# A change to a kernel

A Trainium2 kernel in raw Bass. Each change is traced through the code before it is run; then its result is given, and at the end why.

## The reference

~~~python
import numpy as np
import jax
import jax.numpy as jnp
def _softmax(x, axis=-1):
    return jax.nn.softmax(x, axis=axis)
def _gelu(x):
    return jax.nn.gelu(x, approximate=True)
def _silu(x):
    return jax.nn.silu(x)
def _sigmoid(x):
    return jax.nn.sigmoid(x)
def _layernorm(x, axis=-1, eps=1e-05):
    m = jnp.mean(x, axis=axis, keepdims=True)
    v = jnp.var(x, axis=axis, keepdims=True)
    return (x - m) / jnp.sqrt(v + eps)
def _scatter_add(tgt, idx, src, axis=0):
    return tgt.at[idx].add(src)
def _segment_sum(src, seg, n):
    return jax.ops.segment_sum(src, seg, n)
kernel_name = 'mk_adj_resnorm_d1_adj_r2_442dab'
def setup_inputs(seed: int=0):
    np.random.seed(seed)
    _w = jnp.asarray
    def _rec_inputs():
        import jax
        import jax.numpy as jnp
        _gk = jax.random.key(seed)
        x = -9.806e-05 + 1 * jax.random.normal(jax.random.fold_in(_gk, 1), (4096, 128), jnp.float32)
        _a = jax.random.bernoulli(jax.random.fold_in(_gk, 2), 0.000976562, (4096, 4096))
        _a = jnp.logical_or(_a, jnp.swapaxes(_a, -1, -2))
        _a = jnp.logical_or(_a, jnp.eye(4096, dtype=bool))
        adj = _a.astype(jnp.int32)
        return (x, adj)
    x, adj = _rec_inputs()
    def _L0_gnn_setup():
        import jax, jax.numpy as jnp
        import numpy as np
        NEG_INF = -9000000000000000.0
        LEAKY_SLOPE = 0.2
        key = jax.random.key(seed)
        k1, k2, k3, k4 = jax.random.split(key, 4)
        N, dim = (2048, 128)
        hidden = jax.random.normal(k1, (N, dim), dtype=jnp.float32)
        adj = jax.random.randint(k2, (N, N), 0, 5)
        W = jax.random.normal(k3, (4, dim), dtype=jnp.float32) * (1.0 / np.sqrt(dim))
        b = jax.random.normal(k4, (4,), dtype=jnp.float32) * 0.01
        return {'hidden': hidden, 'adj': adj, 'W': W, 'b': b}
    _L0_gnn_all = _L0_gnn_setup()
    _L0_gnn_in = {k: v for k, v in _L0_gnn_all.items() if k in ('W', 'b')}
    del _L0_gnn_all
    return {'x': x, 'adj': adj, 'L0_gnn_W': _L0_gnn_in['W'], 'L0_gnn_b': _L0_gnn_in['b']}
def reference(x, adj, L0_gnn_W, L0_gnn_b):
    import jax
    import jax.numpy as jnp
    def _L0_gnn_ref(hidden, adj, W, b):
        import jax, jax.numpy as jnp
        import numpy as np
        NEG_INF = -9000000000000000.0
        LEAKY_SLOPE = 0.2
        hw = hidden[None, :, :] * W[:, None, :]
        e = jnp.einsum('knd,md->knm', hw, hidden) + b[:, None, None]
        e = jax.nn.leaky_relu(e, negative_slope=LEAKY_SLOPE)
        neg = jnp.asarray(NEG_INF, dtype=e.dtype)
        alpha = jnp.where(adj == 1, e[0], neg)
        alpha = jnp.where(adj == 2, e[1], alpha)
        alpha = jnp.where(adj == 3, e[2], alpha)
        alpha = jnp.where(adj == 4, e[3], alpha)
        alpha = jax.nn.softmax(alpha, axis=-1)
        return alpha @ hidden
    x = _layernorm(x + _L0_gnn_ref(x, adj, L0_gnn_W, L0_gnn_b), axis=-1)
    return x
_drawn_inputs = setup_inputs
def setup_inputs(seed=0):
    import zlib
    import numpy as np
    out = dict(_drawn_inputs(seed))
    spreads = {}
    factors = {'L0_gnn_b': 50.318}
    for name, (base, spread) in spreads.items():
        noise = np.random.default_rng([zlib.crc32(name.encode()), seed]).standard_normal(out[name].shape)
        drawn = base * np.exp(spread * noise) if base else spread * noise
        out[name] = jnp.asarray(drawn.astype(out[name].dtype))
    for name, factor in factors.items():
        out[name] = (out[name] * factor).astype(out[name].dtype)
    return out
~~~

## The kernel

This version passes the check below. Parts that the changes do not touch are left out, as marked.

~~~python
import concourse.bass as bass
from concourse import mybir
from contextlib import ExitStack
P = 128
BANK = 512
SLOPE = 0.2
EPS = 1e-5
NEG = -9000000000000000.0
BIG = 2.0 ** 63
X_SCALE = 16.0
XW_SCALE = 64.0
PROB_SCALE = 4096.0
SCORE_SCALE = X_SCALE * XW_SCALE
KINK = 1.0 / SLOPE - 1.0
TINY_SUM = 1e-30
FLAG_SCORE = 1e15
FLAG_PART = 32768.0
UNITS = 8
TURNED = 2
UNITS_T = UNITS - TURNED
EXPS = UNITS_T // 2 + TURNED % 2
def graph_attention(nc, x_d, adj_d, w_d, b_d, out_d):
    f32, f16, bf16, i32 = mybir.dt.float32, mybir.dt.float16, mybir.dt.bfloat16, mybir.dt.int32
    ALU, ACT, AX = mybir.AluOpType, mybir.ActivationFunctionType, mybir.AxisListType
    N, D = x_d.shape
    HEADS = w_d.shape[0]
    TILES = N // P
    PAIRS = TILES // 2
    HALF = 2 * BANK
    QUARTERS = N // HALF
    BLOCKS = BANK // P
# ... lines 32 to 36 left out
    with ctx:
        def sb(name, shape, dt):
            return ctx.enter_context(nc.sbuf_tensor(name, shape, dt))
        def ps(name, shape, dt):
            return ctx.enter_context(nc.psum_tensor(name, shape, dt))
        def sem(name):
            return ctx.enter_context(nc.semaphore(name))
# ... lines 44 to 51 left out
        relu = sb("relu", [P, 2, HALF], f32)
        probs = sb("probs", [P, 2, N], f32)
        probT_hi = sb("probT_hi", [P, 4, BANK], f16)
        probT_lo = sb("probT_lo", [P, 4, BANK], f16)
        turn = sb("turn", [P, 2, 2 * TURNED * BANK], f16)
        turned = sb("turned", [P, 2, 2 * TURNED * BLOCKS, P], f16)
        ident = sb("ident", [P, P], f32)
        ident_mask = sb("ident_mask", [P, P], bf16)
# ... lines 60 to 63 left out
        kink_bias = sb("kink_bias", [P, 1], f32)
        chunk_max = sb("chunk_max", [P, 2, QUARTERS], f32)
        row_max = sb("row_max", [P, TILES], f32)
        max_part = sb("max_part", [P, 2], f32)
        max_kink = sb("max_kink", [P, 2], f32)
        shift = sb("shift", [P, 2], f32)
        part_sum = sb("part_sum", [P, 1], f32)
        started = sb("started", [P, 1], f32)
        inv_sum = sb("inv_sum", [P, 2], f32)
        y_hi = sb("y_hi", [P, 2, D], f32)
        y = sb("y", [P, 2, D], f32)
        stats = sb("stats", [P, 2, 6], f32)
        mean_var = sb("mean_var", [P, 2, 2], f32)
        var_eps = sb("var_eps", [P, 2], f32)
        rstd = sb("rstd", [P, 2], f32)
        warm = sb("warm", [P, 1], f32)
        minus_half = sb("minus_half", [P, 1], f32)
        normed = sb("normed", [P, 2, D], f32)
# ... lines 82 to 92 left out
        trans_ps = work_ps[:, 0:3, :]
# ... lines 94 to 115 left out
        masked_ready = sem("masked_ready")
        relu_ready = sem("relu_ready")
        leaky_ready = sem("leaky_ready")
        last_leaky_ready = sem("last_leaky_ready")
        max_part_ready = sem("max_part_ready")
        max_kink_ready = sem("max_kink_ready")
        shift_ready = sem("shift_ready")
        probs_ready = sem("probs_ready")
        turn_exp_ready = sem("turn_exp_ready")
        turned_in = [sem(f"turned_in{s}") for s in range(2)]
        transposed = sem("transposed")
        high_ready = sem("high_ready")
        low_ready = sem("low_ready")
# ... lines 129 to 135 left out
        eps_added = sem("eps_added")
        rstd_ready = sem("rstd_ready")
        norm_ready = sem("norm_ready")
        stored = [sem(f"stored{s}") for s in range(2)]
# ... lines 140 to 161 left out
        block = ctx.enter_context(nc.Block())
        def back(r, lag):
            return (r - lag) // UNITS, (r - lag) % UNITS
        def back_t(j, r, lag):
            for i in range(2):
                off, u = back(r, lag - 2 + i)
                if isinstance(j, int) and 2 * j + off == i:
                    return off, u
            off, u = back(r, lag)
            return (-2 * TILES, u) if first(2 * j + off, 2) else (off, u)
        def back_0(j, r, lag):
            off, u = back(r, lag - 2)
            if isinstance(j, int) and 2 * j + off == 0:
                return off, u
            off, u = back(r, lag)
            return (-2 * TILES, u) if first(2 * j + off) else (off, u)
        def bank(i, g):
            return (UNITS * i + g) % 3
        def wait_bank(eng, i, g):
            if first(i):
                eng.wait_ge(xT_split, 3 if g < 2 else 4)
                eng.wait_ge(xwT_split, 3 if g < 2 else 4)
            if UNITS * i + g >= 3:
                eng.wait_ge(low_ready, UNITS * i + g - 2)
        def probT_slot(i, g):
            return (UNITS_T * i + g - TURNED) % 4
        def wait_probT(eng, i, g):
            k = UNITS_T * i + g - TURNED - 4
            if k >= 0:
                t = k % UNITS_T
                eng.wait_ge(mixed, UNITS * (k // UNITS_T) + t + (2 if t == UNITS_T - 1 else 1))
        def is_last(tile):
            return isinstance(tile, int) and tile == TILES - 1
        def exists(tile):
            return not isinstance(tile, int) or 0 <= tile < TILES
        def first(tile, n=1):
            return isinstance(tile, int) and tile < n
        def over_pairs(eng, pair, peeled, drained=2):
            for j in range(peeled):
                pair(j)
# ... lines 202 to 205 left out
        def written_out(pair, drained=2):
            for j in range(PAIRS + drained):
                pair(j)
        def set_up_ps(c):
            return work_ps[:, 2 * (c % 2):2 * (c % 2) + 2, :].rearrange("p a b -> p (a b)")
        def settled(eng):
            eng.sem_inc(passed, 1)
        WARM_UP = 8
        KEEP_WARM = 4
        HEAD = 1
        HEAD_RELU_LAG = 2
        HEAD_MASKED_LAG = 3
        MASKED_LAG = 2
        RELU_LAG = 3
        EXP_LAG = 10
        LAST_LEAKY_LAG = 11
        T_LAG = 13
        TURN_EXP_LAG = T_LAG - 1
        HI_LAG = T_LAG
        LO_LAG = T_LAG + 1
        MIX_LAG = T_LAG + 2
        NORM_LAG = MIX_LAG + 22
        X_RANGE_AT = (5, 9, 13)
        RANGE_FLAGS_AT = (2, 4, 5, 6)
        FLAGS_AT = (6, 7, 8, 12, 13)
        @block.sync
        def _(sp):
            n = TILES // QUARTERS
            for c in range(QUARTERS):
                sp.dma_start(x[:, n * c:n * c + n, :], x_rows[:, n // 2 * c:n // 2 * c + n // 2, :, :]).then_inc(x_loaded[c], 16)
                if c == 1:
                    sp.dma_start(adj[:, 0, 0:N // 2], adj_rows[0, :, 0, 0:N // 2]).then_inc(adj_begun[0], 16)
            sp.dma_start(adj[:, 0, N // 2:N], adj_rows[0, :, 0, N // 2:N]).then_inc(adj_loaded[0], 16)
            sp.dma_start(adj[:, 1, 0:N // 2], adj_rows[1, :, 0, 0:N // 2]).then_inc(adj_begun[1], 16)
            sp.dma_start(adj[:, 1, N // 2:N], adj_rows[1, :, 0, N // 2:N]).then_inc(adj_loaded[1], 16)
            STORE_LAG = 6
            TURN_LAG = 3
            def pair(j):
                for s in range(2):
                    i = 2 * j + s
                    if exists(i) and not first(i, 2):
                        sp.wait_ge(mask_ready, QUARTERS * i - QUARTERS)
                        sp.dma_start(adj[:, s, :], adj_rows[s, :, bass.ds(j, 1), :]).then_inc(adj_loaded[s], 16)
                    k = i - STORE_LAG
                    if exists(k):
                        store(k, j - 3, s)
                    if exists(i - TURN_LAG):
                        turn_tile(i - TURN_LAG, 1 - s)
            def turn_tile(k, s):
                if not first(k, 2):
                    sp.wait_ge(mixed, UNITS * k - UNITS)
                    settled(sp)
                sp.wait_ge(low_ready, UNITS * k + TURNED)
                settled(sp)
                sp.dma_start_transpose(turned[:, s, :, :], turn[:, s, :]).then_inc(turned_in[s], 16)
            def store(k, a, s):
                sp.wait_ge(norm_ready, k + 1)
                settled(sp)
                sp.dma_start(out_rows[s, :, bass.ds(a, 1), :], normed[:, s, :]).then_inc(stored[s], 16)
            over_pairs(sp, pair, peeled=3, drained=3)
            sp.wait_ge(flag_ready, 1)
            general = sp.value_load(flag_word[0:1, 0:1], min_val=0, max_val=1)
            for s in range(2):
# ... lines 269 to 278 left out
        def _(pool):
# ... lines 280 to 288 left out
            def make_mask(i, s, c):
                cols = slice(HALF * c, HALF * c + HALF)
                if first(i, 2) and c < 2:
                    pool.wait_ge(adj_begun[s], 16)
                elif c == 0 or first(i, 2):
                    pool.wait_ge(adj_loaded[s], 8 * (i - s) + 16)
                if not first(i, 2):
                    pool.wait_ge(masked_ready, QUARTERS * i - 2 * QUARTERS + c + 1)
                settled(pool)
                nc.gpsimd.tensor_scalar(mask[:, s, cols], adj[:, s, cols], -1.0, BIG,
                                        ALU.add, ALU.mult).then_inc(mask_ready, 1)
            def leaky(i, s, c):
                width = HALF if c < QUARTERS - 1 else BANK
                part = probs[:, s, HALF * c:HALF * c + width]
                pool.wait_ge(relu_ready, QUARTERS * i + c + 1)
                nc.gpsimd.tensor_tensor(part, part, relu[:, c % 2, 0:width], ALU.add).then_inc(leaky_ready, 1)
            def deviation(i, s):
                pool.wait_ge(eps_added, i + 1)
                nc.gpsimd.tensor_tensor(rstd[:, s:s + 1], var_eps[:, s:s + 1], minus_half[:, :],
                                        ALU.pow).then_inc(rstd_ready, 1)
            for c in range(QUARTERS):
                make_mask(0, 0, c)
            def pair(j):
                for s in range(2):
                    i = 2 * j + s
                    for c in range(QUARTERS):
                        if exists(i) and not first(i, HEAD):
                            leaky(i, s, c)
                        if c == 1 and exists(i - 3):
                            deviation(i - 3, 1 - s)
                        if exists(i + 1):
                            make_mask(i + 1, 1 - s, c)
            for j in range(3):
                pair(j)
            with pool.Fori(3, PAIRS - 1) as j:
                pair(j)
            for j in range(PAIRS - 1, PAIRS + 1):
                pair(j)
            deviation(TILES - 1, 1)
            pool.wait_ge(flag_ready, 1)
            general = pool.value_load(flag_word[0:1, 0:1], min_val=0, max_val=1)
            with pool.If(general > 0):
                for s in range(2):
                    pool.wait_ge(stored[s], 16 * PAIRS)
                with pool.Fori(0, TILES) as t:
                    pool.wait_ge(g_var, t + 1)
                    settled(pool)
                    nc.gpsimd.tensor_scalar(var_eps[:, 0:1], mean_var[:, 0, 1:2], EPS, None,
# ... lines 337 to 347 left out
        def _(pe):
# ... lines 349 to 413 left out
                    nc.tensor.matmul(out, ident_mask[:, :], mask[:, 0, cols], start=False, stop=True)\
                        .then_inc(scores_ready, 1)
            def transposes(j, r):
                off, g = back_t(j, r, T_LAG)
                i = 2 * j + off
                if not exists(i) or g < TURNED:
                    return
                pe.wait_ge(probs_ready, EXPS * i + g // 2 - TURNED // 2 + 1)
                wait_bank(pe, i, g)
                for k in range(BLOCKS):
                    m = g * BANK + k * P
                    last = nc.tensor.transpose(trans_ps[:, bank(i, g), P * k:P * k + P], probs[:, off % 2, m:m + P],
                                               ident[:, :])
                last.then_inc(transposed, 1)
            def mix(j, r):
                off, g = back_t(j, r, MIX_LAG)
                i = 2 * j + off
                if exists(i) and g >= TURNED:
                    if g == TURNED and not first(i):
                        pe.wait_ge(y_ready, i)
                    mix_unit(i, g)
                    n = g - (UNITS - 3 if is_last(i) else UNITS - 2)
                    if 0 <= n < TURNED:
                        mix_turned(i, off % 2, n)
            def mix_block(m, hi, lo, begin, end):
                nc.tensor.matmul(mixed_ps[:, 0:2 * D + 1], hi, xparts[:, m, 0:2 * D + 1], start=begin,
                                 stop=False, skip_group_check=True)
                return nc.tensor.matmul(mixed_ps[:, D:2 * D + 1], lo, xparts[:, m, D:2 * D + 1], start=False,
                                        stop=end, skip_group_check=True)
# ... lines 443 to 454 left out
            def mix_turned(i, s, g):
                if g == 0:
                    pe.wait_ge(turned_in[s], 8 * (i - s) + 16)
                for k in range(BLOCKS):
                    m = g * BLOCKS + k
                    last = mix_block(m, turned[:, s, m, :], turned[:, s, TURNED * BLOCKS + m, :],
                                     False, not is_last(i) and m == TURNED * BLOCKS - 1)
                last.then_inc(mixed, 1)
            def pair(j):
                for r in range(2 * UNITS):
                    if isinstance(j, int) and j == 2 and r == 0:
                        pe.wait_ge(xwT_split, QUARTERS)
                    scores(j, r)
                    if isinstance(j, int) and j == 0 and r in (1, 3):
                        make_xT(2 + r // 2)
                    transposes(j, r)
                    if isinstance(j, int) and j == PAIRS and r == 10:
                        pe.wait_ge(flag_cleared, 1)
                        pe.wait_ge(flag_local, 1)
                        nc.tensor.transpose(score_ps[:, 0, 0:P], flag_wide[:, :], ident[:, :]).then_inc(flag_turned, 1)
                    mix(j, r)
# ... lines 476 to 511 left out
        def _(act):
# ... lines 513 to 545 left out
            def do_head_relu(j, r):
# ... lines 547 to 557 left out
                nc.scalar.activation(relu[:, c % 2, :], score_ps[:, c % 2, :], ACT.Relu,
                                     bias=relu_bias[:, :], scale=KINK).then_inc(relu_ready, 1)
            def do_relu(j, r):
                off, u = back(r, RELU_LAG)
                i = 2 * j + off
                if u % 2 or first(i, HEAD) or not exists(i):
                    return
                q = QUARTERS * i + u // 2
                c = u // 2
                act.wait_ge(masked_ready, q + 1)
                if c >= 2 or not first(i, HEAD + 1):
                    act.wait_ge(leaky_ready, QUARTERS * (i - HEAD) + c - 1)
                if c == 1 and not first(i, HEAD + 1):
                    act.wait_ge(last_leaky_ready, i - HEAD)
                nc.scalar.activation(relu[:, c % 2, :], probs[:, off % 2, HALF * c:HALF * c + HALF], ACT.Relu,
                                     bias=relu_bias[:, :], scale=KINK).then_inc(relu_ready, 1)
            def do_exp(j, r):
                off, u = back(r, EXP_LAG)
                i = 2 * j + off
                if u % 2 or not exists(i):
                    return
                if first(i):
                    if u == 0:
                        exp_chunk(i, off % 2, 0)
                    if u < UNITS - 2:
                        exp_chunk(i, off % 2, u // 2 + 1)
                else:
                    exp_chunk(i, off % 2, u // 2)
            def wait_leaky(i, c):
                act.wait_ge(shift_ready, i + 1)
                if first(i, HEAD):
                    act.wait_ge(masked_ready, QUARTERS * i + c + 1)
                else:
                    act.wait_ge(leaky_ready, QUARTERS * (i - HEAD) + c + 1)
                    if c == QUARTERS - 1:
                        act.wait_ge(last_leaky_ready, i - HEAD + 1)
            def exp_chunk(i, s, c):
                cols = slice(max(HALF * c, TURNED * BANK), HALF * c + HALF)
                if cols.start >= cols.stop:
                    return
                wait_leaky(i, c)
                part = probs[:, s, cols]
                nc.scalar.activation(part, part, ACT.Exp, bias=shift[:, s:s + 1],
                                     scale=1.0 / SCORE_SCALE).then_inc(probs_ready, 1)
            def do_turn_exp(j, r):
                off, g = back_t(j, r, TURN_EXP_LAG)
                i = 2 * j + off
                if g >= TURNED or not exists(i):
                    return
                s = off % 2
                wait_leaky(i, 0)
                wait_bank(act, i, g)
                nc.scalar.activation(trans_ps[:, bank(i, g), :], probs[:, s, g * BANK:g * BANK + BANK], ACT.Exp,
                                     bias=shift[:, s:s + 1], scale=1.0 / SCORE_SCALE).then_inc(turn_exp_ready, 1)
            def do_high(j, r):
                off, g = back_t(j, r, HI_LAG)
                i = 2 * j + off
                if not exists(i):
                    return
                s = off % 2
                if g < TURNED:
                    act.wait_ge(turn_exp_ready, TURNED * i + g + 1)
                    if not first(i, 2):
                        act.wait_ge(turned_in[s], 8 * (i - s))
                    out = turn[:, s, g * BANK:g * BANK + BANK]
                else:
                    act.wait_ge(transposed, UNITS_T * i + g - TURNED + 1)
                    wait_probT(act, i, g)
                    out = probT_hi[:, probT_slot(i, g), :]
                nc.scalar.activation(out, trans_ps[:, bank(i, g), :], ACT.Copy,
                                     scale=PROB_SCALE).then_inc(high_ready, 1)
            def pair(j):
                for r in range(2 * UNITS):
                    do_head_relu(j, r)
                    do_turn_exp(j, r)
                    do_high(j, r)
                    do_relu(j, r)
                    do_exp(j, r)
                    if isinstance(j, int) and j == 0 and r == 9:
                        xwT_high(2)
                        xwT_high(3)
                    if isinstance(j, int) and j == 0 and r in (3, 5):
                        xT_high(2 + r // 4)
                    if isinstance(j, int) and j == 0 and r == 7:
                        x_high(3)
# ... lines 643 to 661 left out
        def _(dve):
# ... lines 663 to 665 left out
            def split_xT(c):
                cols = slice(HALF * c, HALF * c + HALF)
                dve.wait_ge(xT_hi_ready, c + 1)
                nc.vector.scalar_tensor_tensor(out=xT_lo[:, cols], in0=set_up_ps(c), scalar=X_SCALE,
                                               in1=xT_hi[:, cols], op0=ALU.mult, op1=ALU.subtract)\
                    .then_inc(xT_split, 1)
# ... lines 672 to 678 left out
            def do_x_low(c):
                rows = slice(TILES // QUARTERS * c, TILES // QUARTERS * (c + 1))
                dve.wait_ge(xparts_hi, c + 1)
                nc.vector.scalar_tensor_tensor(out=xparts[:, rows, 0:D], in0=x[:, rows, :], scalar=X_SCALE,
                                               in1=xparts[:, rows, D:2 * D], op0=ALU.mult, op1=ALU.subtract)\
                    .then_inc(xparts_ready, 1)
# ... lines 685 to 699 left out
            nc.vector.tensor_scalar(relu_bias[:, :], b_all[:, 0:1], KINK * SLOPE * SCORE_SCALE, None,
                                    ALU.mult).then_inc(bias_ready, 1)
            do_x_low(1)
            split_xwT(0)
            split_xT(1)
            do_x_low(2)
            split_xwT(1)
            def do_low(j, r):
                off, g = back_t(j, r, LO_LAG)
                i = 2 * j + off
                if not exists(i):
                    return
                dve.wait_ge(high_ready, UNITS * i + g + 1)
                s = off % 2
                if g < TURNED:
                    if not first(i, 2):
                        dve.wait_ge(turned_in[s], 8 * (i - s))
                    hi = turn[:, s, g * BANK:g * BANK + BANK]
                    lo = turn[:, s, (TURNED + g) * BANK:(TURNED + g) * BANK + BANK]
                else:
                    wait_probT(dve, i, g)
                    hi, lo = probT_hi[:, probT_slot(i, g), :], probT_lo[:, probT_slot(i, g), :]
                nc.vector.scalar_tensor_tensor(out=lo, in0=trans_ps[:, bank(i, g), :], scalar=PROB_SCALE,
                                               in1=hi, op0=ALU.mult, op1=ALU.subtract).then_inc(low_ready, 1)
            def max_of(i, s, c):
                return chunk_max[:, s, c:c + 1] if c < QUARTERS - 1 else row_max[:, bass.ds(i, 1)]
# ... lines 726 to 767 left out
                    in1=mask[:, s, HALF * c:HALF * c + HALF],
                    scale=1.0, scalar=chunk_max[:, s, c - 1:c] if c else -3e38, op0=ALU.add, op1=ALU.max,
                    accum_out=max_of(i, s, c)).then_inc(masked_ready, 1)
            def do_last_leaky(j, r):
                off, u = back(r, LAST_LEAKY_LAG)
                i = 2 * j + off
                if u or first(i, HEAD) or not exists(i):
                    return
                dve.wait_ge(relu_ready, QUARTERS * i + QUARTERS)
                part = probs[:, off % 2, N - BANK:N]
                nc.vector.tensor_tensor(part, part, relu[:, 1, BANK:HALF], ALU.add).then_inc(last_leaky_ready, 1)
            def do_max(j, r, step):
                off, u = back(r, MASKED_LAG + (6, 7)[step])
                i = 2 * j + off
                if u or first(i, HEAD) or not exists(i):
                    return
                s = off % 2
                m = row_max[:, bass.ds(i, 1)]
                if step == 0:
                    dve.wait_ge(masked_ready, QUARTERS * i + QUARTERS)
                    if first(i, HEAD + 1):
                        dve.wait_ge(bias_ready, 3)
                    nc.vector.tensor_scalar(max_part[:, s:s + 1], m, -1.0 / SCORE_SCALE, None,
                                            ALU.mult).then_inc(max_part_ready, 1)
                    nc.vector.tensor_scalar(max_kink[:, s:s + 1], m, -KINK / SCORE_SCALE, kink_bias[:, :],
                                            ALU.mult, ALU.add).then_inc(max_kink_ready, 1)
                else:
                    dve.wait_ge(max_part_ready, i - HEAD + 1)
                    dve.wait_ge(max_kink_ready, i - HEAD + 1)
                    nc.vector.tensor_scalar(shift[:, s:s + 1], max_kink[:, s:s + 1], 0.0, max_part[:, s:s + 1],
                                            ALU.min, ALU.add).then_inc(shift_ready, 1)
            def do_tail(j, r, step):
                off, u = back_0(j, r, MIX_LAG + (8, 8, 8, 10, 10, 11)[step])
                i = 2 * j + off
                if u or not exists(i):
                    return
                s = off % 2
                if step == 0:
                    dve.wait_ge(mixed, UNITS * i + UNITS)
                    nc.vector.reciprocal(inv_sum[:, s:s + 1], mixed_ps[:, 2 * D:2 * D + 1]).then_inc(inv_ready, 1)
                elif step == 1:
                    dve.wait_ge(inv_ready, i + 1)
                    nc.vector.scalar_tensor_tensor(out=y_hi[:, s, :], in0=mixed_ps[:, D:2 * D],
                                                   scalar=inv_sum[:, s:s + 1],
                                                   in1=x[:, bass.ds(i, 1), :].rearrange("p a d -> p (a d)"),
                                                   op0=ALU.mult, op1=ALU.add).then_inc(y_hi_ready, 1)
                elif step == 2:
                    dve.wait_ge(y_hi_ready, i + 1)
                    if not first(i, 2):
                        dve.wait_ge(norm_ready, i - 1)
                    nc.vector.scalar_tensor_tensor(out=y[:, s, :], in0=mixed_ps[:, 0:D],
                                                   scalar=inv_sum[:, s:s + 1], in1=y_hi[:, s, :],
                                                   op0=ALU.mult, op1=ALU.add).then_inc(y_ready, 1)
                elif step == 3:
                    dve.wait_ge(y_ready, i + 1)
                    nc.vector.bn_stats(stats[:, s, :], y[:, s, :]).then_inc(stats_ready, 1)
                elif step == 4:
                    dve.wait_ge(stats_ready, i + 1)
                    settled(dve)
                    nc.vector.bn_aggr(mean_var[:, s, :], stats[:, s, :]).then_inc(var_ready, 1)
                else:
                    dve.wait_ge(var_ready, i + 1)
                    nc.vector.tensor_scalar(var_eps[:, s:s + 1], mean_var[:, s, 1:2], EPS, None,
                                            ALU.add).then_inc(eps_added, 1)
            def do_norm(j, r):
                for i, slot in ((TILES - 2, -2), (2 * j + back(r, NORM_LAG)[0], 0)):
                    off, u = back(r, NORM_LAG + slot)
                    if u or 2 * j + off != i or not exists(i) or (slot == 0 and i == TILES - 2):
                        continue
                    s = i % 2
                    dve.wait_ge(rstd_ready, i + 1)
                    if not first(i, 2):
                        dve.wait_ge(stored[s], 8 * (i - s))
                    nc.vector.tensor_scalar(normed[:, s, :], y[:, s, :], mean_var[:, s, 0:1], rstd[:, s:s + 1],
                                            ALU.subtract, ALU.mult).then_inc(norm_ready, 1)
            def do_range_flags(step):
                n = QUARTERS
                if step == 0:
                    nc.vector.tensor_scalar(w_limit[:, 0:1], w_scaled[:, :], 1.0 / FLAG_PART, None,
                                            ALU.mult).then_inc(flag_step, 1)
                    dve.wait_ge(flag_step, n + 1)
                    nc.vector.tensor_scalar(flag_scaled[:, 0:n], flag_parts[:, 0:n], X_SCALE / FLAG_PART, None,
                                            ALU.mult).then_inc(flag_step, 1)
                elif step == 1:
                    dve.wait_ge(flag_step, n + 2)
# ... lines 853 to 883 left out
            def pair(j):
                for r in range(2 * UNITS):
                    do_tail(j, r, 0)
                    do_head_masked(j, r)
                    do_low(j, r)
                    do_tail(j, r, 1)
                    do_tail(j, r, 2)
                    do_tail(j, r, 3)
                    do_norm(j, r)
                    do_masked(j, r)
                    do_tail(j, r, 5)
                    do_max(j, r, 1)
                    do_tail(j, r, 4)
                    do_last_leaky(j, r)
                    if isinstance(j, int) and j == 0 and r in (4, 6):
                        split_xT(r // 2)
                    if isinstance(j, int) and j == 0 and r == 8:
                        do_x_low(3)
                    if isinstance(j, int) and j == 0 and r == 11:
                        split_xwT(3)
                    if isinstance(j, int) and j == 1 and r in X_RANGE_AT:
                        do_range_flag(1 + X_RANGE_AT.index(r))
                    if isinstance(j, int) and j == PAIRS and r in RANGE_FLAGS_AT:
                        do_range_flags(RANGE_FLAGS_AT.index(r))
                    if isinstance(j, int) and j == PAIRS and r in FLAGS_AT:
                        do_flags(FLAGS_AT.index(r))
                    do_max(j, r, 0)
                    do_head_max(j, r)
                    if isinstance(j, int) and j == 0 and r == 9:
                        split_xwT(2)
# ... lines 914 to 916 left out
            with dve.If(general > 0):
                dve.wait_ge(norm_ready, TILES)
                STEPS = HEADS + UNITS * (4 + 3 * HEADS) + 4
                with dve.Fori(0, TILES) as t:
# ... lines 921 to 966 left out
                    STEPS_USED = done
                assert STEPS_USED == HEADS + UNITS * (4 + 3 * HEADS) + 4, STEPS_USED
            dve.nop()
_INS = ["x", "adj", "L0_gnn_W", "L0_gnn_b"]
def kernel(**inputs):
# ... lines 972 to 977 left out
    for name in _INS:
        a = np.ascontiguousarray(inputs[name])
        arrays[f"in_{name}"] = a
        args.append(nc.dram_tensor(f"in_{name}", a.shape, mb.dt.from_np(a.dtype), kind="ExternalInput").ap())
    out = nc.dram_tensor("out", inputs["x"].shape, mb.dt.float32, kind="ExternalOutput").ap()
# ... lines 983 to 985 left out
~~~

## The check

Each version is built for the chip and then run in the instruction-level simulator with its race detector on. The run must end, and the outputs must be finite and agree with the reference within bounds. A version can fail by a data race, a semaphore race, a deadlock, NaN or inf, wrong values, a read of memory that it has not written, or a refusal by the build. The simulator fills memory that was never written with NaN and refuses most reads of bytes that still belong to an earlier tile. The race detector takes semaphore waits and drains, with what follows from them, as order. Queue order serves between TensorE's matmuls and transposes, except in the row-tile case below; on another engine it does not order a compute instruction's write after an earlier compute instruction's read, whatever the distance. It also counts as data races, when nothing orders them, two engines on one PSUM bank and 32-partition quadrant, reads included; two matmuls from different row tiles of one tiling mode into one bank and quadrant; and two Pool instructions in which different Q7 cores both read or both write the same 16 partitions, the cores being counted from each operand's start partition. A wait on an engine's compute instruction covers its earlier compute instructions. Most reads of SBUF or PSUM bytes last written under another tensor's name are refused, padding included.

## Change 1, to the kernel above

~~~diff
--- before.py
+++ after.py
@@ -16,7 +16,8 @@
 FLAG_SCORE = 1e15
 FLAG_PART = 32768.0
 UNITS = 8
-TURNED = 2
+TURNED = 3
+PEAKED = 2
 UNITS_T = UNITS - TURNED
 EXPS = UNITS_T // 2 + TURNED % 2
 def graph_attention(nc, x_d, adj_d, w_d, b_d, out_d):
@@ -53,7 +54,8 @@
         probs = sb("probs", [P, 2, N], f32)
         probT_hi = sb("probT_hi", [P, 4, BANK], f16)
         probT_lo = sb("probT_lo", [P, 4, BANK], f16)
-        turn = sb("turn", [P, 2, 2 * TURNED * BANK], f16)
+        turn = sb("turn", [P, 2 * TURNED * BANK], f16)
+        flat = sb("flat", [P, PEAKED * BANK], f32)
         turned = sb("turned", [P, 2, 2 * TURNED * BLOCKS, P], f16)
         ident = sb("ident", [P, P], f32)
         ident_mask = sb("ident_mask", [P, P], bf16)
@@ -67,6 +69,8 @@
         max_part = sb("max_part", [P, 2], f32)
         max_kink = sb("max_kink", [P, 2], f32)
         shift = sb("shift", [P, 2], f32)
+        steep = sb("steep", [P, 2], f32)
+        neg_mean = sb("neg_mean", [P, 2], f32)
         part_sum = sb("part_sum", [P, 1], f32)
         started = sb("started", [P, 1], f32)
         inv_sum = sb("inv_sum", [P, 2], f32)
@@ -116,12 +120,14 @@
         masked_ready = sem("masked_ready")
         relu_ready = sem("relu_ready")
         leaky_ready = sem("leaky_ready")
-        last_leaky_ready = sem("last_leaky_ready")
         max_part_ready = sem("max_part_ready")
         max_kink_ready = sem("max_kink_ready")
         shift_ready = sem("shift_ready")
         probs_ready = sem("probs_ready")
         turn_exp_ready = sem("turn_exp_ready")
+        steep_ready = sem("steep_ready")
+        flat_ready = sem("flat_ready")
+        larger_ready = sem("larger_ready")
         turned_in = [sem(f"turned_in{s}") for s in range(2)]
         transposed = sem("transposed")
         high_ready = sem("high_ready")
@@ -162,13 +168,6 @@
         block = ctx.enter_context(nc.Block())
         def back(r, lag):
             return (r - lag) // UNITS, (r - lag) % UNITS
-        def back_t(j, r, lag):
-            for i in range(2):
-                off, u = back(r, lag - 2 + i)
-                if isinstance(j, int) and 2 * j + off == i:
-                    return off, u
-            off, u = back(r, lag)
-            return (-2 * TILES, u) if first(2 * j + off, 2) else (off, u)
         def back_0(j, r, lag):
             off, u = back(r, lag - 2)
             if isinstance(j, int) and 2 * j + off == 0:
@@ -190,6 +189,15 @@
             if k >= 0:
                 t = k % UNITS_T
                 eng.wait_ge(mixed, UNITS * (k // UNITS_T) + t + (2 if t == UNITS_T - 1 else 1))
+        def due(j, r, lag, lag_0=None):
+            t = 2 * UNITS * j + r
+            if lag_0 is not None and t == lag_0:
+                return 0
+            i, u = divmod(t - lag, UNITS)
+            return i if u == 0 and 0 <= i < TILES and (lag_0 is None or i > 0) else None
+        def turn_free(eng, i):
+            if not first(i):
+                eng.wait_ge(turned_in[(i - 1) % 2], 16 * ((i - 1) // 2 + 1))
         def is_last(tile):
             return isinstance(tile, int) and tile == TILES - 1
         def exists(tile):
@@ -218,13 +226,13 @@
         MASKED_LAG = 2
         RELU_LAG = 3
         EXP_LAG = 10
-        LAST_LEAKY_LAG = 11
         T_LAG = 13
+        PEAK_EXP_LAG = EXP_LAG + 1
+        LARGER_LAG = PEAK_EXP_LAG + 1
         TURN_EXP_LAG = T_LAG - 1
         HI_LAG = T_LAG
         LO_LAG = T_LAG + 1
         MIX_LAG = T_LAG + 2
-        NORM_LAG = MIX_LAG + 22
         X_RANGE_AT = (5, 9, 13)
         RANGE_FLAGS_AT = (2, 4, 5, 6)
         FLAGS_AT = (6, 7, 8, 12, 13)
@@ -238,7 +246,7 @@
             sp.dma_start(adj[:, 0, N // 2:N], adj_rows[0, :, 0, N // 2:N]).then_inc(adj_loaded[0], 16)
             sp.dma_start(adj[:, 1, 0:N // 2], adj_rows[1, :, 0, 0:N // 2]).then_inc(adj_begun[1], 16)
             sp.dma_start(adj[:, 1, N // 2:N], adj_rows[1, :, 0, N // 2:N]).then_inc(adj_loaded[1], 16)
-            STORE_LAG = 6
+            STORE_LAG = 5
             TURN_LAG = 3
             def pair(j):
                 for s in range(2):
@@ -248,7 +256,7 @@
                         sp.dma_start(adj[:, s, :], adj_rows[s, :, bass.ds(j, 1), :]).then_inc(adj_loaded[s], 16)
                     k = i - STORE_LAG
                     if exists(k):
-                        store(k, j - 3, s)
+                        store(k, j - 3 + s, 1 - s)
                     if exists(i - TURN_LAG):
                         turn_tile(i - TURN_LAG, 1 - s)
             def turn_tile(k, s):
@@ -257,7 +265,7 @@
                     settled(sp)
                 sp.wait_ge(low_ready, UNITS * k + TURNED)
                 settled(sp)
-                sp.dma_start_transpose(turned[:, s, :, :], turn[:, s, :]).then_inc(turned_in[s], 16)
+                sp.dma_start_transpose(turned[:, s, :, :], turn[:, :]).then_inc(turned_in[s], 16)
             def store(k, a, s):
                 sp.wait_ge(norm_ready, k + 1)
                 settled(sp)
@@ -298,26 +306,34 @@
                 nc.gpsimd.tensor_scalar(mask[:, s, cols], adj[:, s, cols], -1.0, BIG,
                                         ALU.add, ALU.mult).then_inc(mask_ready, 1)
             def leaky(i, s, c):
-                width = HALF if c < QUARTERS - 1 else BANK
-                part = probs[:, s, HALF * c:HALF * c + width]
-                pool.wait_ge(relu_ready, QUARTERS * i + c + 1)
-                nc.gpsimd.tensor_tensor(part, part, relu[:, c % 2, 0:width], ALU.add).then_inc(leaky_ready, 1)
+                part = probs[:, s, HALF * c:HALF * c + HALF]
+                pool.wait_ge(relu_ready, QUARTERS * HEAD + (QUARTERS - 1) * (i - HEAD) + c)
+                nc.gpsimd.tensor_tensor(part, part, relu[:, c % 2, :], ALU.add).then_inc(leaky_ready, 1)
             def deviation(i, s):
-                pool.wait_ge(eps_added, i + 1)
+                pool.wait_ge(eps_added, 2 * i + 2)
                 nc.gpsimd.tensor_tensor(rstd[:, s:s + 1], var_eps[:, s:s + 1], minus_half[:, :],
                                         ALU.pow).then_inc(rstd_ready, 1)
+            def normalise(i, s):
+                pool.wait_ge(rstd_ready, i + 1)
+                if not first(i, 2):
+                    pool.wait_ge(stored[s], 8 * (i - s))
+                settled(pool)
+                nc.gpsimd.tensor_scalar(normed[:, s, :], y[:, s, :], neg_mean[:, s:s + 1], rstd[:, s:s + 1],
+                                        ALU.add, ALU.mult).then_inc(norm_ready, 1)
             for c in range(QUARTERS):
                 make_mask(0, 0, c)
             def pair(j):
                 for s in range(2):
                     i = 2 * j + s
                     for c in range(QUARTERS):
-                        if exists(i) and not first(i, HEAD):
+                        if exists(i) and not first(i, HEAD) and c > 0:
                             leaky(i, s, c)
                         if c == 1 and exists(i - 3):
                             deviation(i - 3, 1 - s)
                         if exists(i + 1):
                             make_mask(i + 1, 1 - s, c)
+                        if c == 1 and exists(i - 3):
+                            normalise(i - 3, 1 - s)
             for j in range(3):
                 pair(j)
             with pool.Fori(3, PAIRS - 1) as j:
@@ -325,6 +341,7 @@
             for j in range(PAIRS - 1, PAIRS + 1):
                 pair(j)
             deviation(TILES - 1, 1)
+            normalise(TILES - 1, 1)
             pool.wait_ge(flag_ready, 1)
             general = pool.value_load(flag_word[0:1, 0:1], min_val=0, max_val=1)
             with pool.If(general > 0):
@@ -414,7 +431,7 @@
                     nc.tensor.matmul(out, ident_mask[:, :], mask[:, 0, cols], start=False, stop=True)\
                         .then_inc(scores_ready, 1)
             def transposes(j, r):
-                off, g = back_t(j, r, T_LAG)
+                off, g = back_0(j, r, T_LAG)
                 i = 2 * j + off
                 if not exists(i) or g < TURNED:
                     return
@@ -426,15 +443,19 @@
                                                ident[:, :])
                 last.then_inc(transposed, 1)
             def mix(j, r):
-                off, g = back_t(j, r, MIX_LAG)
+                off, g = back_0(j, r, MIX_LAG)
                 i = 2 * j + off
                 if exists(i) and g >= TURNED:
                     if g == TURNED and not first(i):
                         pe.wait_ge(y_ready, i)
                     mix_unit(i, g)
-                    n = g - (UNITS - 3 if is_last(i) else UNITS - 2)
+                    n = g - (UNITS - 1 - TURNED if is_last(i) else UNITS - 2)
                     if 0 <= n < TURNED:
                         mix_turned(i, off % 2, n)
+                off, g = back_0(j, r, MIX_LAG + UNITS)
+                i = 2 * j + off
+                if g == 0 and exists(i) and not is_last(i):
+                    mix_turned(i, off % 2, TURNED - 1)
             def mix_block(m, hi, lo, begin, end):
                 nc.tensor.matmul(mixed_ps[:, 0:2 * D + 1], hi, xparts[:, m, 0:2 * D + 1], start=begin,
                                  stop=False, skip_group_check=True)
@@ -560,15 +581,13 @@
             def do_relu(j, r):
                 off, u = back(r, RELU_LAG)
                 i = 2 * j + off
-                if u % 2 or first(i, HEAD) or not exists(i):
+                if u % 2 or u == 0 or first(i, HEAD) or not exists(i):
                     return
                 q = QUARTERS * i + u // 2
                 c = u // 2
                 act.wait_ge(masked_ready, q + 1)
-                if c >= 2 or not first(i, HEAD + 1):
-                    act.wait_ge(leaky_ready, QUARTERS * (i - HEAD) + c - 1)
-                if c == 1 and not first(i, HEAD + 1):
-                    act.wait_ge(last_leaky_ready, i - HEAD)
+                if c == QUARTERS - 1 or not first(i, HEAD + 1):
+                    act.wait_ge(leaky_ready, (QUARTERS - 1) * (i - HEAD) + c - 2)
                 nc.scalar.activation(relu[:, c % 2, :], probs[:, off % 2, HALF * c:HALF * c + HALF], ACT.Relu,
                                      bias=relu_bias[:, :], scale=KINK).then_inc(relu_ready, 1)
             def do_exp(j, r):
@@ -577,10 +596,10 @@
                 if u % 2 or not exists(i):
                     return
                 if first(i):
-                    if u == 0:
-                        exp_chunk(i, off % 2, 0)
                     if u < UNITS - 2:
                         exp_chunk(i, off % 2, u // 2 + 1)
+                elif u == 0:
+                    exp_flat(i, off % 2)
                 else:
                     exp_chunk(i, off % 2, u // 2)
             def wait_leaky(i, c):
@@ -588,38 +607,48 @@
                 if first(i, HEAD):
                     act.wait_ge(masked_ready, QUARTERS * i + c + 1)
                 else:
-                    act.wait_ge(leaky_ready, QUARTERS * (i - HEAD) + c + 1)
-                    if c == QUARTERS - 1:
-                        act.wait_ge(last_leaky_ready, i - HEAD + 1)
+                    act.wait_ge(leaky_ready, (QUARTERS - 1) * (i - HEAD) + c)
             def exp_chunk(i, s, c):
                 cols = slice(max(HALF * c, TURNED * BANK), HALF * c + HALF)
-                if cols.start >= cols.stop:
-                    return
                 wait_leaky(i, c)
                 part = probs[:, s, cols]
                 nc.scalar.activation(part, part, ACT.Exp, bias=shift[:, s:s + 1],
                                      scale=1.0 / SCORE_SCALE).then_inc(probs_ready, 1)
+            def exp_flat(i, s):
+                act.wait_ge(shift_ready, i + 1)
+                if not first(i, HEAD + 1):
+                    act.wait_ge(larger_ready, PEAKED * (i - HEAD))
+                nc.scalar.activation(flat[:, :], probs[:, s, 0:PEAKED * BANK], ACT.Exp, bias=shift[:, s:s + 1],
+                                     scale=1.0 / SCORE_SCALE).then_inc(flat_ready, 1)
             def do_turn_exp(j, r):
-                off, g = back_t(j, r, TURN_EXP_LAG)
-                i = 2 * j + off
-                if g >= TURNED or not exists(i):
-                    return
-                s = off % 2
-                wait_leaky(i, 0)
+                for g in range(TURNED):
+                    lag = PEAK_EXP_LAG if g < PEAKED else TURN_EXP_LAG
+                    i = due(j, r, lag + g, TURN_EXP_LAG - 2 + g)
+                    if i is not None:
+                        exp_unit(i, i % 2, g)
+            def exp_unit(i, s, g):
                 wait_bank(act, i, g)
-                nc.scalar.activation(trans_ps[:, bank(i, g), :], probs[:, s, g * BANK:g * BANK + BANK], ACT.Exp,
-                                     bias=shift[:, s:s + 1], scale=1.0 / SCORE_SCALE).then_inc(turn_exp_ready, 1)
+                part = probs[:, s, g * BANK:g * BANK + BANK]
+                if g < PEAKED and not first(i, HEAD):
+                    act.wait_ge(steep_ready, i - HEAD + 1)
+                    bias, scale = steep[:, s:s + 1], (1.0 + KINK) / SCORE_SCALE
+                else:
+                    wait_leaky(i, g * BANK // HALF)
+                    bias, scale = shift[:, s:s + 1], 1.0 / SCORE_SCALE
+                nc.scalar.activation(trans_ps[:, bank(i, g), :], part, ACT.Exp, bias=bias,
+                                     scale=scale).then_inc(turn_exp_ready, 1)
             def do_high(j, r):
-                off, g = back_t(j, r, HI_LAG)
+                off, g = back_0(j, r, HI_LAG)
                 i = 2 * j + off
                 if not exists(i):
                     return
-                s = off % 2
                 if g < TURNED:
-                    act.wait_ge(turn_exp_ready, TURNED * i + g + 1)
-                    if not first(i, 2):
-                        act.wait_ge(turned_in[s], 8 * (i - s))
-                    out = turn[:, s, g * BANK:g * BANK + BANK]
+                    if g < PEAKED and not first(i, HEAD):
+                        act.wait_ge(larger_ready, PEAKED * (i - HEAD) + g + 1)
+                    else:
+                        act.wait_ge(turn_exp_ready, TURNED * i + g + 1)
+                    turn_free(act, i)
+                    out = turn[:, g * BANK:g * BANK + BANK]
                 else:
                     act.wait_ge(transposed, UNITS_T * i + g - TURNED + 1)
                     wait_probT(act, i, g)
@@ -629,8 +658,8 @@
             def pair(j):
                 for r in range(2 * UNITS):
                     do_head_relu(j, r)
+                    do_high(j, r)
                     do_turn_exp(j, r)
-                    do_high(j, r)
                     do_relu(j, r)
                     do_exp(j, r)
                     if isinstance(j, int) and j == 0 and r == 9:
@@ -705,17 +734,15 @@
             do_x_low(2)
             split_xwT(1)
             def do_low(j, r):
-                off, g = back_t(j, r, LO_LAG)
+                off, g = back_0(j, r, LO_LAG)
                 i = 2 * j + off
                 if not exists(i):
                     return
                 dve.wait_ge(high_ready, UNITS * i + g + 1)
-                s = off % 2
                 if g < TURNED:
-                    if not first(i, 2):
-                        dve.wait_ge(turned_in[s], 8 * (i - s))
-                    hi = turn[:, s, g * BANK:g * BANK + BANK]
-                    lo = turn[:, s, (TURNED + g) * BANK:(TURNED + g) * BANK + BANK]
+                    turn_free(dve, i)
+                    hi = turn[:, g * BANK:g * BANK + BANK]
+                    lo = turn[:, (TURNED + g) * BANK:(TURNED + g) * BANK + BANK]
                 else:
                     wait_probT(dve, i, g)
                     hi, lo = probT_hi[:, probT_slot(i, g), :], probT_lo[:, probT_slot(i, g), :]
@@ -768,16 +795,16 @@
                     in1=mask[:, s, HALF * c:HALF * c + HALF],
                     scale=1.0, scalar=chunk_max[:, s, c - 1:c] if c else -3e38, op0=ALU.add, op1=ALU.max,
                     accum_out=max_of(i, s, c)).then_inc(masked_ready, 1)
-            def do_last_leaky(j, r):
-                off, u = back(r, LAST_LEAKY_LAG)
-                i = 2 * j + off
-                if u or first(i, HEAD) or not exists(i):
-                    return
-                dve.wait_ge(relu_ready, QUARTERS * i + QUARTERS)
-                part = probs[:, off % 2, N - BANK:N]
-                nc.vector.tensor_tensor(part, part, relu[:, 1, BANK:HALF], ALU.add).then_inc(last_leaky_ready, 1)
+            def do_larger(j, r, g):
+                i = due(j, r, LARGER_LAG + g)
+                if i is None or first(i, HEAD):
+                    return
+                dve.wait_ge(flat_ready, i - HEAD + 1)
+                dve.wait_ge(turn_exp_ready, TURNED * i + g + 1)
+                out = trans_ps[:, bank(i, g), :]
+                nc.vector.tensor_tensor(out, out, flat[:, g * BANK:g * BANK + BANK], ALU.max).then_inc(larger_ready, 1)
             def do_max(j, r, step):
-                off, u = back(r, MASKED_LAG + (6, 7)[step])
+                off, u = back(r, MASKED_LAG + (6, 7, 7)[step])
                 i = 2 * j + off
                 if u or first(i, HEAD) or not exists(i):
                     return
@@ -791,13 +818,17 @@
                                             ALU.mult).then_inc(max_part_ready, 1)
                     nc.vector.tensor_scalar(max_kink[:, s:s + 1], m, -KINK / SCORE_SCALE, kink_bias[:, :],
                                             ALU.mult, ALU.add).then_inc(max_kink_ready, 1)
+                elif step == 2:
+                    dve.wait_ge(shift_ready, i + 1)
+                    nc.vector.tensor_scalar(steep[:, s:s + 1], shift[:, s:s + 1], kink_bias[:, :], None,
+                                            ALU.subtract).then_inc(steep_ready, 1)
                 else:
                     dve.wait_ge(max_part_ready, i - HEAD + 1)
                     dve.wait_ge(max_kink_ready, i - HEAD + 1)
                     nc.vector.tensor_scalar(shift[:, s:s + 1], max_kink[:, s:s + 1], 0.0, max_part[:, s:s + 1],
                                             ALU.min, ALU.add).then_inc(shift_ready, 1)
             def do_tail(j, r, step):
-                off, u = back_0(j, r, MIX_LAG + (8, 8, 8, 10, 10, 11)[step])
+                off, u = back_0(j, r, MIX_LAG + (10, 10, 10, 12, 12, 13)[step])
                 i = 2 * j + off
                 if u or not exists(i):
                     return
@@ -827,19 +858,10 @@
                     nc.vector.bn_aggr(mean_var[:, s, :], stats[:, s, :]).then_inc(var_ready, 1)
                 else:
                     dve.wait_ge(var_ready, i + 1)
+                    nc.vector.tensor_scalar(neg_mean[:, s:s + 1], mean_var[:, s, 0:1], -1.0, None,
+                                            ALU.mult).then_inc(eps_added, 1)
                     nc.vector.tensor_scalar(var_eps[:, s:s + 1], mean_var[:, s, 1:2], EPS, None,
                                             ALU.add).then_inc(eps_added, 1)
-            def do_norm(j, r):
-                for i, slot in ((TILES - 2, -2), (2 * j + back(r, NORM_LAG)[0], 0)):
-                    off, u = back(r, NORM_LAG + slot)
-                    if u or 2 * j + off != i or not exists(i) or (slot == 0 and i == TILES - 2):
-                        continue
-                    s = i % 2
-                    dve.wait_ge(rstd_ready, i + 1)
-                    if not first(i, 2):
-                        dve.wait_ge(stored[s], 8 * (i - s))
-                    nc.vector.tensor_scalar(normed[:, s, :], y[:, s, :], mean_var[:, s, 0:1], rstd[:, s:s + 1],
-                                            ALU.subtract, ALU.mult).then_inc(norm_ready, 1)
             def do_range_flags(step):
                 n = QUARTERS
                 if step == 0:
@@ -885,16 +907,17 @@
                 for r in range(2 * UNITS):
                     do_tail(j, r, 0)
                     do_head_masked(j, r)
+                    do_tail(j, r, 5)
+                    do_larger(j, r, 0)
                     do_low(j, r)
                     do_tail(j, r, 1)
                     do_tail(j, r, 2)
                     do_tail(j, r, 3)
-                    do_norm(j, r)
                     do_masked(j, r)
-                    do_tail(j, r, 5)
                     do_max(j, r, 1)
                     do_tail(j, r, 4)
-                    do_last_leaky(j, r)
+                    do_max(j, r, 2)
+                    do_larger(j, r, 1)
                     if isinstance(j, int) and j == 0 and r in (4, 6):
                         split_xT(r // 2)
                     if isinstance(j, int) and j == 0 and r == 8:
~~~

### Trace

1. The diff, hunk by hunk.
- Constants: TURNED 2 to 3, PEAKED = 2, hence UNITS_T = 5 and EXPS = 3.
- Buffers: `turn` loses its two slots; `flat`, `steep`, `neg_mean` are new.
- Semaphores: `last_leaky_ready` goes; `steep_ready`, `flat_ready`, `larger_ready` come.
- Helpers: `back_t` goes; `due` and `turn_free` come. Lags: LAST_LEAKY_LAG and NORM_LAG go, PEAK_EXP_LAG = 11 and LARGER_LAG = 12 come.
- SP: STORE_LAG 5, new store arguments, the transpose reads the single `turn`.
- Pool: `leaky` takes full chunks, only c = 1, 2, 3, with new `relu_ready` values; `deviation` waits for 2i + 2; `normalise` is new.
- PE: `back_0` timing, and the third turned unit is mixed eight rounds later.
- ACT: `do_relu` skips c = 0 and has new `leaky_ready` values; `exp_flat` and `exp_unit` are new; `do_high` changes its waits.
- DVE: `do_low` uses single `turn`; `do_larger` and `do_max` step 2 are new; the last leaky and `do_norm` go; the tail lags move and `eps_added` counts twice.

2. Exp counts. `cols` starts at max(1024c, 1536), so c = 1 covers 1536:2048 and c = 2, 3 are full: three increments a tile. `transposes` waits for 3i + g//2 - 1 + 1: g = 3 gives 3i + 1, g = 4, 5 give 3i + 2, g = 6, 7 give 3i + 3. Each matches the chunk that wrote the columns. Tile 0 runs chunks 1, 2, 3 at u = 0, 2, 4.

3. Mixed counts. A normal tile goes g3, g4, g5, g6, turned0, g7, turned1, then turned2 in the next tile's g = 0 round: 8 increments. `wait_probT` wants 6 for t = 4 (g = 7), which is the sixth. For t = 3 it wants 4, the fourth. These agree.

4. Does single `turn` race or lock? `turn_free` waits for `turned_in[(i-1)%2]` at 16·((i-1)//2 + 1): tile 1 waits for slot 0 at 16, tile 2 for slot 1 at 16. This is full completion of the previous transpose, as the Trainium skill's DMA page asks. SP issues transpose k after store k-2, whose `normalise` belongs to Pool step k+1. That step's `leaky(k+1, 1)` needs ACT relu at round 8k + 13, before `high(k+1, 0)` at 8k + 21. No cycle here.

5. Peaked PSUM banks. `exp_unit(i, 0)` is at round 8i + 11 and waits for `low_ready` 8i - 2, made by low(i-1, 5) at the same round on DVE. `do_larger(i, 0)` at 8i + 12 waits for 3i + 1; unit 1 is exponentiated at 8i + 12 after low(i-1, 6); `do_larger(i, 1)` is at 8i + 13. ACT's high waits for `larger_ready`, 2(i-1) + g + 1. Unit 2 is at 8i + 14, high at 8i + 15. Ordered by semaphores, and DVE's `tensor_tensor` has one PSUM input, the other being SBUF `flat`. The `flat` rewrite waits for `larger_ready` 2(i-1), both reads of the tile before.

6. Normalisation. `neg_mean` then `var_eps` give 2 increments, and Pool waits for 2i + 2 before using either. DVE rewrites `y` after `norm_ready` i - 1, so `neg_mean` of two tiles ago is read by then. `normed` waits for `stored[s]` at 8(i - s), 16 for tile 2. Operands are all SBUF.

7. Leaky counts on Pool. `relu_ready` for (i, c) is 4 + 3(i-1) + c: tile 1 gives 5, 6, 7; tile 2 gives 8, 9, 10. Tile 0 supplies 4 through the head relu (partly left out). `leaky_ready` after `leaky(i, c)` stands at 3(i-1) + c: tile 1 gives 1, 2, 3; tile 2 gives 4, 5, 6.

8. Are the `relu` slots free when ACT rewrites them? Writes go to `relu[:, c % 2, :]`, and c now runs 1, 2, 3, 1, 2, 3. The slots are therefore 1, 0, 1, 1, 0, 1: c = 3 of one tile and c = 1 of the next share slot 1 back to back. The wait is `act.wait_ge(leaky_ready, (QUARTERS - 1) * (i - HEAD) + c - 2)`.
- Tile 1, c = 3: waits for 1, the read of (1, 1). Right.
- Tile 2, c = 1: waits for 3 + 1 - 2 = 2, the read of (1, 2) in slot 0. The earlier reader of slot 1 is `leaky(1, 1, 3)`, whose increment makes 3. One short.
- Tile 2, c = 2: waits for 3, enough. Tile 2, c = 3: waits for 4, right.
- A middle tile, 10, c = 1: waits for 26, needs 27. Last tile, 31: waits for 89, needs 90.
The removed `last_leaky_ready` wait stood at c = 1 as well, beside a `leaky_ready` wait that then covered chunk 3's first half.

9. Could another path order `leaky(1, 1, 3)` before relu(2, 1) at round 21? In Pool's stream the order is leaky(1,1), make_mask(2,1), leaky(1,2), make_mask(2,2), leaky(1,3), make_mask(2,3). ACT's `masked_ready` wait for tile 2 chunk 1 is 10; the matching mask chunk is made before `leaky(1, 3)`. The `mask_ready` wait in `do_masked` is left out, but its data need is only chunk 1.
ACT's own earlier waits: exp_chunk(1, 1) at round 20 wants `leaky_ready` 1; exp_chunk(1, 2) at round 22 and exp_chunk(1, 3) at 24 come later, and only the latter wants 3. `exp_flat(1)` wants `shift_ready`, and `exp_unit(1, 0)` at 19 and `exp_unit(1, 1)` at 20 want `steep_ready`; these stem from DVE max work on `row_max`. `do_larger` wants `flat_ready` and `turn_exp_ready`, both ACT's. The transposes of tile 1 units 6 and 7, which follow exp chunk 3, are rounds 27 and 28. None reaches Pool's read of slot 1. Program order on ACT does not order Pool's read.

10. Result of 8 and 9: ACT writes `relu[:, 1, :]` for (2, 1) while Pool's read for (1, 3) may be unfinished. The Trainium skill's architecture page says engines run in parallel and synchronise only through semaphores. No printed wait covers this pair. The check's detector needs order, not luck of timing.

11. Remaining places. `steep` is written after `shift_ready` i + 1 and read after `steep_ready`; its count per tile is 1, against a wait of i - HEAD + 1. Mathematically, max of the two exponentials is the exponential of the larger line, with `steep` = `shift` - `kink_bias` and slope 1 + KINK. The sign of `kink_bias` comes from a left-out line, though `max_kink` adds it with slope -KINK, which agrees.

12. Forecast: the write-after-read on `relu` slot 1 between ACT's `do_relu` at c = 1 and Pool's `leaky` at c = 3 of the previous tile is first met at tile 2 and repeats in every later tile. No deadlock or count mismatch was found ahead of it. The one doubt is an unprinted wait in `do_masked` stronger than its data need. A data race is the expected first failure.

Verdict before the run: it fails with a data race (chance of passing: 9 in 100).

### Result

The version failed with a data race.

~~~text
RaceCondition: Single-core race (core 0)
WRITE(relu) without proper synchronization with prior op READ(relu) which is Pool instruction #25, but this WRITE is only synchronized with Pool instructions through #23.
Prior Instruction I-295 :  PL TensorTensor wait:S[relu_ready]>=7 out=[dt.float32@probs_set+7168:[[8192, 128], [1, 1024]]] in=[dt.float32@probs_set+7168:[[8192, 128], [1, 1024]], dt.float32@relu_set+1024:[[2048, 128], [1, 1024]]] op=AluOpType.add  update:S[leaky_ready]++1
Current Instruction I-5224 : ACT Activation wait:S[leaky_ready]>=2 out=[dt.float32@relu_set+1024:[[2048, 128], [1, 1024]]] in=[dt.float32@probs_set+1024:[[8192, 128], [1, 1024]], dt.float32@relu_bias_set:[[1, 128], [1, 1]], 4, 0] func=ActivationFunctionType.Relu  update:S[relu_ready]++1
~~~

## Trying a fix

Step 8 found it: I-5224 is `do_relu` for tile 2, c = 1, rewriting slot 1 at `leaky_ready` >= 2. The reader I-295 is tile 1's c = 3 `leaky`, whose increment makes 3. The repair must supply 3(i - HEAD) at c = 1; the other two values suffice.

~~~diff
--- before.py
+++ after.py
@@ -588,5 +588,5 @@
                 act.wait_ge(masked_ready, q + 1)
                 if c == QUARTERS - 1 or not first(i, HEAD + 1):
-                    act.wait_ge(leaky_ready, (QUARTERS - 1) * (i - HEAD) + c - 2)
+                    act.wait_ge(leaky_ready, (QUARTERS - 1) * (i - HEAD) + max(c - 2, 0))
                 nc.scalar.activation(relu[:, c % 2, :], probs[:, off % 2, HALF * c:HALF * c + HALF], ACT.Relu,
                                      bias=relu_bias[:, :], scale=KINK).then_inc(relu_ready, 1)
~~~

The waits become 3(i - 1), 3(i - 1) and 3(i - 1) + 1, covering slot 1's last reader at c = 1. The new wait needs `leaky(i - 1, s, 3)`, fed by a relu four rounds earlier; the Pool masks before it need only tile i - 2, so no cycle appears. No count or space changes. A hidden fault in `do_masked`'s unprinted waits, or in values after tile 2, remains the main risk, though the printed chains balance. Chance of passing: 80 in 100.

The patched version passed the check.

The run confirms that the race on `relu` is gone and that none follows; the patched version was not run on a chip. The patch cures the fault. At c = 2 the count 3(i - 1) exceeds the need by one, but c = 1 has waited for it already. ACT only gives up the unsafe overlap. "need only tile i - 2" omits `make_mask`'s wait for `adj_loaded`. The "unprinted waits" were rightly left as a risk.

## Why change 1 failed

A reuse of a buffer slot must be ordered after the slot's last reader; here no other wait supplies that order, so the wait must cover the count which that reader makes. The message shows this order missing, and the Trainium skill's architecture page agrees: engines run in parallel and only semaphores order them. Before the change four chunks alternated evenly, and c = 1 waited for `leaky_ready` 4(i - 1) plus `last_leaky_ready` i - 1. A chip is exposed too (not run): when Pool lags, ACT can overwrite values still being added to tile 1's scores.

The trace in hindsight. The forecast of the trace was right, by the right cause. Step 8 decided it and step 9 ruled out the other printed paths. Recounted, tile 10 (26 against 27) and tile 31 (89 against 90) hold, as do the counts of steps 2 to 6. Step 9 left the `mask_ready` wait in the left-out part of `do_masked` open; the message settles it, since it shows ACT's order with Pool stopping short of the read. Step 11's sign of `kink_bias` rested on a left-out line, and the patched version, which keeps that code, settles it within the check's bounds. Step 7's four head increments rest on a partly left-out function; the patched version keeps it and the waits that count them, ran to the end without a race, and so bears them out.

To carry over. When a change alters which chunks a loop runs and the buffer slot is chosen by the chunk's index, list the slot sequence across the tile boundary and check that each reuse is ordered after the last reader of that slot, by its own wait or by an earlier one; one offset may no longer fit every chunk.
